# A change to a kernel

A Trainium2 kernel in raw Bass. Each change is traced through the code before it is run; then its result is given, and at the end why.

## The inputs

From the reference program:

~~~python
kernel_name = 'mk_metaformer_d4_conv_nhwc256_r4_afb31f'
~~~

The reference program's inputs, by name, type and shape:

~~~text
x: float32 [16, 16, 16, 64]
L0_conv_w1: float32 [64]
L0_conv_b1: float32 [1]
L0_conv_w2: float32 [64]
L0_conv_b2: float32 [1]
L0_conv_w3: float32 [64]
L0_conv_b3: float32 [1]
L0_ffn_attention_mask: float32 [8, 1, 1, 1024]
L0_ffn_wr: float32 [64, 1]
L0_ffn_br: float32 [1]
L0_ffn_w1: float32 [64, 256]
L0_ffn_b1: float32 [256]
L0_ffn_w2: float32 [256, 64]
L0_ffn_b2: float32 [64]
L1_conv_om_kernel: float32 [3, 3, 64, 27]
L1_conv_om_bias: float32 [27]
L1_conv_kernel: float32 [576, 64]
L1_conv_bias: float32 [64]
L1_ffn_gate_w: float32 [64, 8]
L1_ffn_gate_b: float32 [8]
L1_ffn_W1: float32 [8, 64, 128]
L1_ffn_b1: float32 [8, 128]
L1_ffn_W2: float32 [8, 128, 64]
L1_ffn_b2: float32 [8, 64]
L2_conv_W: float32 [64, 64]
L2_ffn_router_w: float32 [8, 64]
L2_ffn_w1: float32 [8, 64, 64]
L2_ffn_b1: float32 [8, 64]
L2_ffn_w2: float32 [8, 64, 64]
L2_ffn_b2: float32 [8, 64]
L3_conv_w: float32 [64, 64, 3, 3]
L3_conv_b: float32 [64]
L3_conv_u1: complex64 [64, 1, 1, 1]
L3_conv_u2: complex64 [1, 64, 1, 1]
L3_conv_u3: complex64 [1, 1, 3, 1]
L3_ffn_Wr: float32 [64, 8]
L3_ffn_br: float32 [8]
L3_ffn_ln_g: float32 [8, 64]
L3_ffn_ln_b: float32 [8, 64]
L3_ffn_W1: float32 [8, 64, 256]
L3_ffn_b1: float32 [8, 256]
L3_ffn_W2: float32 [8, 256, 64]
L3_ffn_b2: float32 [8, 64]
~~~

## The kernel

This version passes the check below. Parts that the changes do not touch are left out, as marked.

~~~python
from contextlib import ExitStack
import concourse.bass as bass
from concourse import mybir
F32 = mybir.dt.float32
F32R = mybir.dt.float32r
BF16 = mybir.dt.bfloat16
I32 = mybir.dt.int32
ALU = mybir.AluOpType
ACT = mybir.ActivationFunctionType
AX = mybir.AxisListType
P = 128
C = 64
# ... lines 13 to 16 left out
E = 8
NB = 8
# ... lines 19 to 30 left out
PAIRS = E // 2
# ... lines 32 to 35 left out
CREDIT = 2
# ... lines 37 to 49 left out
def metaformer(nc, a, out):
    ctx = ExitStack()
    with ctx:
# ... lines 53 to 56 left out
        banks = ctx.enter_context(nc.psum_tensor("banks", [P, 8, 512], F32))
        bank = [banks[:, i, :] for i in range(8)]
# ... lines 59 to 86 left out
        before = sb("before", [P, 2, PIX])
# ... lines 88 to 128 left out
        cwide_rows = sb("cwide", [P, PAIRS * BLK])
# ... lines 130 to 146 left out
        S = view(scratch, 0, (3, 2, BLK))
# ... lines 148 to 156 left out
        b2 = {3: sb("b2_3", [P, PAIRS]), 5: sb("b2_5", [P, PAIRS]), 7: sb("b2_7", [P, PAIRS])}
# ... lines 158 to 174 left out
        select = sb("select", [2 * E, PAIRS, P], F32R)
        cwide = cwide_rows[:].rearrange("p (j n) -> p j n", j=PAIRS)
# ... lines 177 to 235 left out
        v_ready = sem("v_ready")
# ... lines 237 to 249 left out
        block_done = sem("block_done")
# ... lines 251 to 271 left out
        wide_copied = sem("wide_copied")
# ... lines 273 to 298 left out
        tval_ready = sem("tval_ready")
# ... lines 300 to 371 left out
        def _(sp):
# ... lines 373 to 384 left out
            with sp.Fori(0, NB) as b:
                sp.wait_ge(block_done, b + (7 * NB + 1 + CREDIT))
# ... lines 387 to 637 left out
        def _(act):
# ... lines 639 to 652 left out
            def prep_router(b, s, u):
                act.wait_ge(v_turned, b + (NB * s + 1 + CREDIT))
# ... lines 655 to 854 left out
            def wide_out(p, j):
                act.wait_ge(wide_psum, p + 1)
                act.wait_ge(pair_used, p + 1)
                act.activation(cwide[:, j, :], bank[4][:, :], ACT.Copy).then_inc(wide_copied, 1)
# ... lines 859 to 867 left out
            def expert_stage(i, s, s_next, wrap):
                units = units_of(s)
                for u in range(2):
                    m = i * 2 + (MOE0[s] + u)
                    p = i * (2 * PAIRS) + (PAIR0[s] + u * PAIRS)
# ... lines 873 to 942 left out
        def _(pe):
            pe.sem_inc(v_turned, CREDIT)
# ... lines 945 to 1049 left out
            def gate_stage(i, s, s_next, wrap):
                for u in range(2):
                    b = i * 2 + u
                    (slot1 if u == 0 else slot3)(i + STEP0[s], bank[7])
                    if u == 0 or not wrap:
                        pe.wait_ge(vt_ready, b + 2)
                        pe.wait_ge(block_done, b + 2)
# ... lines 1057 to 1061 left out
            def topk_stage(i, s, s_next, wrap):
                for u in range(2):
                    b = i * 2 + u
                    pe.wait_ge(vt_ready, b + (NB * s + 1))
                    pe.wait_ge(block_done, b + (NB * s + 1))
# ... lines 1067 to 1071 left out
                    pe.wait_ge(h_ready, i * 4 + (2 * u + 2 + CREDIT))
# ... lines 1073 to 1076 left out
                    pe.wait_ge(block_done, b + (NB * s + CREDIT))
# ... lines 1078 to 1159 left out
            def deform_stage(i, s, s_next, wrap):
                for u in range(2):
# ... lines 1162 to 1182 left out
                    pe.wait_ge(block_done, b + (NB * s + CREDIT))
# ... lines 1184 to 1266 left out
            def second(i, u, s, q):
# ... lines 1268 to 1270 left out
                p = i * (2 * PAIRS) + (PAIR0[s] + u * PAIRS + j)
                opens = q == 0 or pair_of(s, units[q - 1][0]) != j
                closes = q + 1 == len(units) or pair_of(s, units[q + 1][0]) != j
                pe.wait_ge(h_ready, i * (2 * per) + (CHUNK0[s] + u * per + unit[-1] + 1 + CREDIT))
                if opens:
                    pe.wait_ge(pair_used, p + (PAIR_CREDIT - 1))
                for c in unit:
                    w = weight_of(s, c)
                    h = c % 2
                    y = bank[2 + j % 2][:, :] if s == 5 else bank[2 + j % 2][h * C:(h + 1) * C, :]
                    ins = pe.matmul(y, W2[s][:, w, :], hid[:, c % 4, :], start=opens, stop=closes, skip_group_check=True)
                    ins.then_inc(l2_done, 1)
            def turn_cw(m, p, u, at):
                pe.wait_ge(cw_ready, m + 1)
                pe.wait_ge(wide_copied, p + 1)
                for t in range(NT):
                    ins = pe.transpose(at[0:2 * E, t * P:(t + 1) * P], cw[u][:, t, :].bitcast(F32), ident[:])
                ins.then_inc(cw_turned, 1)
            def widen(m, p, j):
                if j == 0:
                    pe.wait_ge(cwt_ready, m + 1)
                else:
                    pe.wait_ge(wide_copied, p + 1)
                pe.matmul(bank[4][:, :], select[:, j, :], cwT[:], start=True, stop=True).then_inc(wide_psum, 1)
            def turn_back(b, m, s, u):
                pe.wait_ge(sum_ready, m + 1)
                pe.wait_ge(block_done, b + (NB * s + CREDIT))
                for t in range(NT):
                    ins = pe.matmul(bank[5][:, t * C:(t + 1) * C], summed[u][:, t * P:(t + 1) * P], fold[:],
                                    start=True, stop=True)
                ins.then_inc(out_psum, 1)
            def expert_early(s):
                if s == 7:
                    pe.wait_ge(xt_ready, 1)
                    pe.wait_ge(split_ready, SPLITS[s] - 3)
                else:
                    pe.wait_ge(vt_ready, NB * s + 1)
                first(0, 0, s, units_of(s)[0])
                pe.wait_ge(vt_ready, NB * s + 1)
                logits(MOE0[s], s, 0)
            def expert_start(s):
                if s == 3:
                    first(0, 0, s, (1,))
                    return
                if s == 5:
                    last_bias()
                if s == 7:
                    pe.wait_ge(split_ready, SPLITS[s])
                turn_cw(MOE0[s], PAIR0[s], 0, bank[4])
            def expert_stage(i, s, s_next, wrap):
                units = units_of(s)
                for u in range(2):
                    b = i * 2 + u
                    m = b + MOE0[s]
                    p = i * (2 * PAIRS) + (PAIR0[s] + u * PAIRS)
                    more = u == 0 or not wrap
                    for q, unit in enumerate(units):
                        j = pair_of(s, unit[0])
                        if q == 0 or pair_of(s, units[q - 1][0]) != j:
                            widen(m, p + j, j)
                        if q + 1 < len(units):
                            first(i, u, s, units[q + 1])
                        if q == 0 and more:
                            pe.wait_ge(vt_ready, b + (NB * s + 2))
                            pe.wait_ge(lg_ready, m + 1)
                            logits(m + 1, s, 1 - u)
                        second(i, u, s, q)
                        if s in STEP0 and q == 0:
                            if not more:
                                pe.wait_ge(vt_ready, NB * (s + 1) + 1)
                            (slot1 if u == 0 else slot3)(i + STEP0[s], bank[6])
                        if s in STEP0 and u == 0 and q == 2:
                            slot2(i + STEP0[s], bank[6])
                        if s == 7 and q == 5:
                            prep_ahead(turn_v, i, u, s, s_next, wrap)
                    if s in STEP0:
                        pe.wait_ge(ch_act, i * 3 + (3 * STEP0[s] + (4 if u == 0 else 5)))
                    if s != 7 and not (s == 3 and u == 1 and wrap):
                        prep_ahead(turn_v, i, u, s, s_next, wrap)
                    prep_ahead(turn_xn, i, u, s, s_next, wrap)
                    if more:
                        turn_cw(m + 1, p + PAIRS, 1 - u, bank[4])
                        if s == 7:
                            pe.wait_ge(xt_ready, b + 2)
                        first(i, u + 1, s, units[0])
                    elif s == 3:
                        attention_products(0)
                    elif s == 5:
                        pe.wait_ge(wide_copied, p + (PAIRS + 1))
                        convolve(0, 0)
                    turn_back(b, m, s, u)
                    if s == 3 and not more:
                        pe.wait_ge(tval_ready, 1)
                        turn_v(1, s_next, 1)
            def attention_products(u):
                image = [slice(m * C, (m + 1) * C) for m in range(2)]
                for h in range(2):
                    for m in range(2):
                        ins = pe.matmul(bank[2 * u + m][:, h * PIX:(h + 1) * PIX], VM[u][image[m], h * P:(h + 1) * P],
                                        VM[u][image[m], :], start=True, stop=True)
                        if h:
                            ins.then_inc(e_psum, 1)
                for h in range(2):
                    for m in range(2):
                        ins = pe.matmul(bank[7 if m == 0 else 6][:, 256 + h * C:256 + (h + 1) * C],
                                        VM[u][image[m], h * P:(h + 1) * P], We[image[m], :], start=True, stop=True)
                ins.then_inc(t_psum, 1)
            def attention_stage(i, s, s_next, wrap):
                for u in range(2):
                    b = i * 2 + u
                    if u == 0 or not wrap:
                        pe.wait_ge(vt_ready, b + (NB * s + 2))
                        pe.wait_ge(tval_ready, b + 1)
                        pe.wait_ge(relu_ready, i * 4 + (2 * u + 2))
                        attention_products(1 - u)
                    pe.wait_ge(block_done, b + (NB * s + 1))
                    pe.wait_ge(sim_ready, b + 1)
                    pe.wait_ge(tval_ready, b + 1)
                    for j in range(2):
                        for m in range(2):
                            ins = pe.matmul(bank[4 + u][m * C:(m + 1) * C, 0:PIX], tval[u][:, 2 * m + j, :],
                                            sim[u][:, m, j * PIX:(j + 1) * PIX], start=(j == 0), stop=(j == 1),
                                            skip_group_check=True)
                    ins.then_inc(ya_psum, 1)
                    if u == 1 and wrap:
                        expert_early(s_next)
                    prep_ahead(prep, i, u, s, s_next, wrap)
                    pe.wait_ge(ya_ready, b + 1)
                    for h in range(2):
                        ins = pe.transpose(bank[4 + u][:, PIX + h * P:PIX + (h + 1) * P], ya[:, h * P:(h + 1) * P], ident[:])
                    ins.then_inc(y_ready, 1)
            def convolve(b, u):
                pe.wait_ge(vt_ready, b + (6 * NB + 1))
                pe.wait_ge(yt_ready, b + (NB - 1))
                for k in range(TAPS):
                    ins = pe.matmul(bank[4 + u][:, :], Ki_cols[:, k, :, :].rearrange("p j o -> p (j o)"),
                                    window(u, slice(0, 2), k), start=(k == 0), stop=(k == TAPS - 1))
                ins.then_inc(y_ready, 1)
            def conv_stage(i, s, s_next, wrap):
                for u in range(2):
                    b = i * 2 + u
                    if u == 0 or not wrap:
                        convolve(b + 1, 1 - u)
                    else:
                        expert_early(s_next)
                    prep_ahead(prep, i, u, s, s_next, wrap)
                    pe.wait_ge(yt_ready, b + (NB + 1))
                    pe.wait_ge(block_done, b + (NB * s + 1))
                    pe.matmul(bank[2 + u][:, PIX:PIX + 1], ones[0:C, 0:P], ones[0:C, 0:1], start=True, stop=True)
                    for t in range(NT):
                        ins = pe.matmul(bank[2 + u][:, t * C:(t + 1) * C], ct[:, t * P:(t + 1) * P], fold[:],
                                        start=True, stop=True)
                    ins.then_inc(y_turned, 1)
            prep(0, 0, 0)
            sigma_start()
            for s, stage in enumerate((gate_stage, topk_stage, deform_stage, expert_stage, attention_stage,
                                       expert_stage, conv_stage, expert_stage)):
                if s:
                    pe.wait_ge(block_done, NB * s + CREDIT)
                if s == 2:
                    deform_start(s)
                elif s in MOE:
                    expert_start(s)
                elif s == 0:
                    gate_start(s)
                elif s == 1:
                    pe.wait_ge(set_vec, 2)
                    prep(1, s, 1)
                trips(pe, s, stage)
        @block.vector
        def _(vec):
            steps = [0]
            def mark(ins):
                steps[0] += 1
                ins.then_inc(vec_step, 1)
            def settle():
                vec.wait_ge(vec_step, steps[0])
            def link(ins):
                mark(ins)
                settle()
            def rewind():
                if steps[0]:
                    settle()
                vec.sem_clear(vec_step)
                steps[0] = 0
            vec.sem_inc(block_done, CREDIT)
            vec.sem_inc(h_ready, CREDIT)
            vec.sem_inc(pair_used, PAIR_CREDIT)
            vec.sem_inc(wide_copied, 1)
            vec.sem_inc(s_ready, 3)
            def kernel_columns():
                vec.wait_ge(set_pe, 1)
                mark(vec.tensor_copy(Ki[:, 0:8, :].rearrange("i k o -> i (k o)"), bank[0][0:C, :]))
                mark(vec.tensor_copy(Ki[:, 8, :], bank[1][0:C, 0:C]))
                settle()
                vec.nop().then_inc(set_vec, 1)
            def gate_weights():
                vec.wait_ge(gate_loaded, 16 * (len(gate_loads[0]) + len(gate_loads[C])))
# ... lines 1469 to 1546 left out
            def prep_split(b, s, u):
# ... lines 1548 to 1557 left out
            def ahead(part, i, u, s, s_next, wrap):
                if u == 0 and s_next < 8:
                    b, s2 = i * 2 + 2 - wrap, s_next
                elif u == 1 and not wrap:
                    b, s2 = i * 2 + 3, s
                elif s_next in EARLY:
                    b, s2 = 1, s_next
                else:
                    return
                if part is prep_stats:
                    part(b, s2)
                else:
                    part(b, s2, u)
            def split_behind(i, u, s, s_next, wrap):
                if u == 0:
                    prep_split(i * 2 + 1, s, 1)
                elif wrap:
                    prep_split(0, s_next, 0)
                else:
                    prep_split(i * 2 + 2, s, 0)
            def xblock(b):
                return X[:, bass.ds(b * NT, NT), :]
            def gate_stage(i, s, s_next, wrap):
                for u in range(2):
# ... lines 1582 to 1599 left out
                    ahead(prep_stats, i, u, s, s_next, wrap)
# ... lines 1601 to 1614 left out
                    ins.then_inc(block_done, 1)
                    vec.wait_ge(block_done, b + (1 + CREDIT))
                    ahead(prep_norm, i, u, s, s_next, wrap)
                    rewind()
            def topk_stage(i, s, s_next, wrap):
                for u in range(2):
                    b = i * 2 + u
                    ahead(prep_stats, i, u, s, s_next, wrap)
# ... lines 1623 to 1639 left out
                    ahead(prep_norm, i, u, s, s_next, wrap)
# ... lines 1641 to 1644 left out
                    vec.tensor_tensor(xblock(b), XV[:], tmp[:], ALU.add).then_inc(block_done, 1)
                    rewind()
                    vec.wait_ge(block_done, b + (NB * s + 1 + CREDIT))
# ... lines 1648 to 1687 left out
            def deform_start(s):
# ... lines 1689 to 1692 left out
                prep_split(1, s, 1)
# ... lines 1694 to 1699 left out
            def deform_stage(i, s, s_next, wrap):
                for u in range(2):
# ... lines 1702 to 1704 left out
                    ahead = (i * 2 + 2 - wrap, s_next, 0) if u == 0 else (i * 2 + 3 - wrap, s_next, 1)
# ... lines 1706 to 1709 left out
                    prep_stats(*ahead[0:2])
# ... lines 1711 to 1715 left out
                    prep_norm(*ahead)
# ... lines 1717 to 1720 left out
                    prep_split(*ahead)
# ... lines 1722 to 1736 left out
                    vec.tensor_tensor(xblock(b), xblock(b), bank[1][:, PIX:2 * PIX].rearrange("p (t c) -> p t c", t=NT),
                                      ALU.add).then_inc(block_done, 1)
                    if more:
                        product(10)
                    rewind()
                    vec.wait_ge(block_done, b + (NB * s + 1 + CREDIT))
            def wide(ap):
                return ap.rearrange("p (t o) -> p t o", o=1).to_broadcast([P, NT, E])
            def choose(m, s):
                vec.wait_ge(logits_ready, m + 1)
                raw = bank[7][:, 0:NT * E].rearrange("p (t e) -> p t e", t=NT)
                if s != 5:
                    link(vec.tensor_tensor(sc[:], raw, bg[s][:].rearrange("p (o e) -> p o e", o=1).to_broadcast([P, NT, E]),
                                           ALU.add))
                    raw = sc[:]
                link(vec.tensor_reduce(mx[:], raw, AX.X, ALU.max))
                link(vec.tensor_tensor(lg[:], raw, wide(mx[:]), ALU.subtract))
                if s == 3:
                    vec.nop().then_inc(lg_ready, 1)
                link(vec.scalar_tensor_tensor(sc[:], lg[:], 0.0, prio[:], ALU.is_equal, ALU.mult))
                link(vec.tensor_reduce(mx[:], sc[:], AX.X, ALU.max))
                link(vec.tensor_tensor(oh1[:], sc[:], wide(mx[:]), ALU.is_equal))
                link(vec.scalar_tensor_tensor(l2[:], oh1[:], -1e30, lg[:], ALU.mult, ALU.add))
                link(vec.tensor_reduce(m2[:], l2[:], AX.X, ALU.max))
                if s != 3:
                    vec.nop().then_inc(lg_ready, 1)
                link(vec.tensor_tensor(oh2[:], l2[:], wide(m2[:]), ALU.is_equal))
                link(vec.tensor_tensor(sc[:], oh2[:], prio[:], ALU.mult))
                link(vec.tensor_reduce(mx[:], sc[:], AX.X, ALU.max))
                link(vec.tensor_tensor(oh2[:], sc[:], wide(mx[:]), ALU.is_equal))
            def weigh(m, s, u):
                vec.wait_ge(ex_ready, m + 1)
                if s == 3:
                    mark(vec.tensor_reduce(zz[:], ex[:], AX.X, ALU.add))
                    link(vec.tensor_tensor(oh1[:], oh1[:], oh2[:], ALU.add))
                    mark(vec.reciprocal(zz[:], zz[:]))
                    link(vec.tensor_tensor(oh1[:], oh1[:], ex[:], ALU.mult))
                else:
                    mark(vec.tensor_scalar(zz[:], ex2[:], 1.0, None, ALU.add))
                    link(vec.tensor_tensor(oh2[:], oh2[:], wide(ex2[:]), ALU.mult))
                    mark(vec.reciprocal(zz[:], zz[:]))
                    link(vec.tensor_tensor(oh1[:], oh1[:], oh2[:], ALU.add))
                link(vec.tensor_tensor(cwf[:], oh1[:], wide(zz[:]), ALU.mult))
                link(vec.tensor_copy(cw[u][:, :, 0:E], cwf[:]))
                vec.tensor_tensor(cw[u][:, :, E:2 * E], cwf[:], cw[u][:, :, 0:E].bitcast(F32), ALU.subtract).then_inc(cw_ready, 1)
            def weight(i, j, s, u):
                per = MOE[s]
                last = max(c for c in range(per) if pair_of(s, c) == j)
                p = i * (2 * PAIRS) + (PAIR0[s] + u * PAIRS + j)
                vec.wait_ge(l2_done, i * (2 * per) + (CHUNK0[s] + u * per + last + 1 + 4))
                vec.wait_ge(wide_copied, p + 2)
                vec.scalar_tensor_tensor(weighted[:] if j else summed[u][:], bank[2 + j % 2][:, :], b2[s][:, j:j + 1],
                                         cwide[:, j, :], ALU.add, ALU.mult).then_inc(pair_used, 1)
                if j:
                    vec.wait_ge(pair_used, p + (PAIR_CREDIT + 1))
                    add = vec.tensor_tensor(summed[u][:], summed[u][:], weighted[:], ALU.add)
                    if j < PAIRS - 1:
                        link(add)
                    else:
                        add.then_inc(sum_ready, 1)
            def expert_start(s):
                if s == 5:
                    last_bias()
                if s != 3:
                    weigh(MOE0[s], s, 0)
                rewind()
            def expert_stage(i, s, s_next, wrap):
                for u in range(2):
                    b = i * 2 + u
                    m = b + MOE0[s]
                    more = u == 0 or not wrap
                    ahead(prep_stats, i, u, s, s_next, wrap)
                    if more:
                        choose(m + 1, s)
                    weight(i, 0, s, u)
                    if s == 5:
                        link(vec.tensor_tensor(xblock(b), xblock(b), V[u][:], ALU.add))
                    ahead(prep_values, i, u, s, s_next, wrap)
                    if more and s != 3:
                        weigh(m + 1, s, 1 - u)
                    weight(i, 1, s, u)
                    ahead(prep_token, i, u, s, s_next, wrap)
                    weight(i, 2, s, u)
                    if more and s == 3:
# ... lines 1821 to 1826 stand in the diff
                    vec.tensor_tensor(xblock(b), xblock(b), bank[5][:, 0:NT * C].rearrange("p (t c) -> p t c", t=NT),
# ... lines 1828 to 1838 stand in the diff
                    ins = vec.tensor_tensor(tval[u][:, 2 * m:2 * m + 2, :],
                                            bank[7 if m == 0 else 6][:, 256:256 + P].rearrange("p (t c) -> p t c", t=2), inv, ALU.mult)
                ins.then_inc(tval_ready, 1)
            def scale_of(u):
                return inv2[u][:].rearrange("p (t o) -> p t o", o=1).to_broadcast([P, NT, C])
            def attention_stage(i, s, s_next, wrap):
                for u in range(2):
# ... lines 1846 to 1855 stand in the diff
                                           inv2[u][:].rearrange("p (h m o) -> p h m o", m=2, o=1).to_broadcast([P, 2, 2, C]), ALU.mult))
                    vec.tensor_tensor(xblock(b), xblock(b), tmp[:], ALU.add).then_inc(block_done, 1)
                    ahead(prep_split, i, u, s, s_next, wrap)
                    rewind()
                    vec.wait_ge(block_done, b + (NB * s + 1 + CREDIT))
            def conv_stage(i, s, s_next, wrap):
                for u in range(2):
                    b = i * 2 + u
                    vec.wait_ge(y_ready, b + (NB + 1))
                    vec.wait_ge(sig_ready, 1)
                    vec.tensor_scalar(ct[:], bank[4 + u][:, :], invsig[:, 0:1], c6b[:, 0:1], ALU.mult, ALU.add).then_inc(yt_ready, 1)
                    ahead(prep_stats, i, u, s, s_next, wrap)
# ... lines 1868 to 1877 stand in the diff
            prep_stats(0, 0)
            prep_norm(0, 0, 0)
            kernel_columns()
            gate_weights()
            prep_split(0, 0, 0)
            rewind()
            for s, stage in enumerate((gate_stage, topk_stage, deform_stage, expert_stage, attention_stage,
                                       expert_stage, conv_stage, expert_stage)):
                if s == 2:
                    deform_start(s)
                elif s in MOE:
                    expert_start(s)
                else:
                    if s == 1:
                        later_weights()
                    if s == 0:
                        vec.wait_ge(x1_loaded, 16)
                    if s < 2:
                        prep_stats(1, s)
                        if s == 0:
                            constants()
                        prep_norm(1, s, 1)
                        rewind()
                trips(vec, s, stage)
_SPLIT = {"L3_conv_u1": "u1", "L3_conv_u2": "u2", "L3_conv_u3": "u3"}
_UNUSED = ("L0_ffn_attention_mask",)
def kernel(**inputs):
    import numpy as _np
    import concourse.bacc as _bacc
    from concourse import mybir as _mybir
    from concourse.bass_utils import run_bass_kernel_spmd as _run
    nc = _bacc.Bacc("TRN2", target_bir_lowering=False, num_devices=1)
    arrays, args = {}, {}
    for name, value in inputs.items():
        if name in _UNUSED:
            continue
        v = _np.ascontiguousarray(value)
        if name in _SPLIT:
            name = _SPLIT[name]
            v = v.reshape(-1).view(_np.float32).reshape(-1, 2)
        arrays[f"in_{name}"] = v
        args[name] = nc.dram_tensor(f"in_{name}", v.shape, _mybir.dt.from_np(v.dtype), kind="ExternalInput").ap()
    out = nc.dram_tensor("out_0", inputs["x"].shape, _mybir.dt.float32, kind="ExternalOutput").ap()
    metaformer(nc, args, out)
    r = _run(nc, [arrays], core_ids=[0])
    return r.results[0]["out_0"]
~~~

## The check

Each version is built for the chip and then run in the instruction-level simulator with its race detector on. The run must end, and the outputs must be finite and agree with the reference within bounds. A version can fail by a data race, a semaphore race, a deadlock, NaN or inf, wrong values, a read of memory that it has not written, or a refusal by the build. The simulator fills memory that was never written with NaN and refuses most reads of bytes that still belong to an earlier tile.

## Change 1, to the kernel above

~~~diff
--- before.py
+++ after.py
@@ -1821,6 +1821,7 @@
                         weigh(m + 1, s, 1 - u)
                     weight(i, 3, s, u)
                     if s == 3 and not more:
+                        attention_norms(0)
                         attention_values(0, 0)
                     ahead(prep_split, i, u, s, s_next, wrap)
                     vec.wait_ge(out_psum, m + 1)
@@ -1828,11 +1829,12 @@
                                       ALU.add).then_inc(block_done, 1)
                     rewind()
                     vec.wait_ge(block_done, b + (NB * s + 1 + CREDIT))
-            def attention_values(b, u):
+            def attention_norms(u):
                 link(vec.tensor_tensor(tmp[:], V[u][:], V[u][:], ALU.mult))
                 link(vec.tensor_reduce(ssq[:], tmp[:], AX.X, ALU.add))
                 link(vec.tensor_scalar(ssq[:], ssq[:], 1e-12, None, ALU.max))
                 link(vec.reciprocal(inv2[u][:], ssq[:]))
+            def attention_values(b, u):
                 vec.wait_ge(t_psum, b + 1)
                 for m in range(2):
                     inv = inv2[u][:].rearrange("p (h m o) -> p h m o", m=2, o=1)[:, :, m].to_broadcast([P, 2, C])
@@ -1846,10 +1848,12 @@
                     b = i * 2 + u
                     ahead(prep_stats, i, u, s, s_next, wrap)
                     if u == 0 or not wrap:
-                        attention_values(b + 1, 1 - u)
+                        attention_norms(1 - u)
                     else:
                         choose(MOE0[s_next], s_next)
                     ahead(prep_norm, i, u, s, s_next, wrap)
+                    if u == 0 or not wrap:
+                        attention_values(b + 1, 1 - u)
                     vec.wait_ge(y_ready, b + 1)
                     turned = bank[4 + u][:, PIX:2 * PIX].rearrange("p (h m c) -> p h m c", h=2, m=2)
                     link(vec.tensor_tensor(tmp[:].rearrange("p (m h) c -> p h m c", m=2), turned,
@@ -1868,10 +1872,10 @@
                     if u == 1 and wrap:
                         choose(MOE0[s_next], s_next)
                     ahead(prep_norm, i, u, s, s_next, wrap)
+                    ahead(prep_split, i, u, s, s_next, wrap)
                     vec.wait_ge(y_turned, b + (NB + 1))
                     vec.tensor_tensor(xblock(b), xblock(b), bank[2 + u][:, 0:PIX].rearrange("p (t c) -> p t c", t=NT),
                                       ALU.add).then_inc(block_done, 1)
-                    ahead(prep_split, i, u, s, s_next, wrap)
                     rewind()
                     vec.wait_ge(block_done, b + (NB * s + 1 + CREDIT))
             vec.wait_ge(x0_loaded, 16)
~~~

### Trace

1. The hunks, in order.
 - Expert stage: `attention_norms(0)` is put before `attention_values(0, 0)`.
 - Definition split: `attention_norms(u)` keeps the four ops on `V[u]`, `tmp`, `ssq` and `inv2[u]`; `attention_values` keeps the `t_psum` wait, the reads of banks 7 and 6 at columns 256 up, and `tval_ready`.
 - Attention stage: norms stay ahead of `ahead(prep_norm, ...)`; values move behind it.
 - Conv stage: `prep_split` moves ahead of the `y_turned` wait and the residual add.

2. Does the expert hunk alter anything? At s=3, last u=1, Vector runs norms(0) then values(0, 0): the same sequence as before. `link` still settles the `reciprocal` before `inv2[0]` is read. This closes.

3. Are the new reads valid in the attention stage? Trip b=0, u=0: norms(1) writes `inv2[1]` through `link`; `prep_norm` for block 2 is for unit 0; values(1, 1) reads `inv2[1]` and writes `tval[1]`. Trip b=1, u=1: norms(0) for block 2 reads `V[0]`, made in trip 0. Last trip b=7: neither call runs, and `choose` stays put. Values no longer touch `tmp` or `ssq`, so later reuse of those by `prep_norm` harms nothing on the printed lines; its body is left out.

4. Can the wait hang? Values in trip b wait for `t_psum` at b+2. TensorE issues `attention_products(1 - u)` at the start of its trip b, after `vt_ready`, `tval_ready` b+1 and `relu_ready`. The printed lines need nothing from values of block b+1 there. No cycle is visible.

5. Are banks 7 and 6 still private while Vector reads them? Products of the next trip wait for `tval_ready` at the previous value, so they cannot overwrite columns 256 up early. The other user to test is the V turning: `prep_ahead(prep, i, u, s, s_next, wrap)`, which TensorE issues in trip b after the `ya_psum` matmuls. Its body is left out, so its bank must come from its callers.

6. The expert stage gives the bank. With `s == 3` at the wrap, `turn_v` is excluded from its usual place, and after `attention_products(0)` and `turn_back` stand `pe.wait_ge(tval_ready, 1)` and `turn_v(1, s_next, 1)`. `tval_ready` is the increment of Vector's read of banks 7 and 6. That turn therefore waits for Vector to finish with those banks. In the STEP0 stages, `slot1`/`slot3` use `bank[6]`, and `pe.wait_ge(ch_act, ...)` stands before `prep_ahead(turn_v, ...)`, which fits turning into bank 6. The columns may be other than 256 up, but the bank is apparently the same.

7. What ordered the turn with the read in the attention stage before? Vector order: values(b+1) read the banks, then `prep_norm` published the V that the turn needs (`v_ready` is declared; its wait is in left-out lines). So the turn followed the reads by data dependence. Now, with b=0: norms(1), `prep_norm(2, 4, 0)`, then values(1, 1). TensorE in trip 0 issues products(1), waits `sim_ready` 1 and `tval_ready` 1 (values of block 0, already done in stage 3), does the ya matmuls, then `prep`. No printed wait asks for `tval_ready` 2. TensorE can write bank 6 while Vector's m=1 `tensor_tensor` reads bank 6 columns 256 to 383. A middle trip b=4 is the same: `tval_ready` 5 waited, 6 needed. In the last trip values are skipped, so nothing overlaps.

8. Do disjoint columns save it? The Trainium skill's PSUM page says accesses of two engines to one bank and quadrant collide whichever columns they touch, and that nothing stalls them. So disjoint columns do not close this.

9. Conv hunk: does the early `prep_split` hang or race? TensorE issues `prep_ahead(prep, ...)` before `yt_ready` and the `y_turned` matmuls, and `ct` was already produced earlier by Vector, so the turns do not need the later add. The expert stage likewise splits before its `out_psum` wait. The added ops precede `rewind`, which settles `vec_step`. `prep_split`'s own waits are left out; no printed line makes them depend on this block's `block_done`.

10. Weighing: the norms split and the conv move close on printed lines as far as they reach. The moved read of banks 7 and 6 loses the order that `prep_norm` gave against the V turning, and the only printed guard for that bank, `tval_ready`, is one short in the attention stage. A PSUM bank conflict is forecast, subject to the left-out body of `prep`.

Verdict before the run: it fails with a data race (chance of passing: 32 in 100).

### Result

The version failed with a data race.

~~~text
PsumBankConflict: PSUM bank conflict (core 0): PE WRITE(banks) and the earlier DVE READ(banks) both use PSUM bank 6, partitions 0-31, and nothing orders them: the earlier instruction is DVE instruction #1263 and engine PE is only synchronized with DVE instructions through #1261.
Prior Instruction I-7870 : DVE TensorTensor out=[dt.float32@tval1_set+128:[[256, 128], [1, 128]]] in=[dt.float32@banks_set+3328:[[4096, 128], [1, 128]], dt.float32@inv21_set+1:[[4, 128], [2, 2], [0, 64]]] op=AluOpType.mult  update:S[tval_ready]++1
Current Instruction I-4939 :  PE Matmult wait:S[v_ready]>=R[PE_tmp_4936] out=[dt.float32@banks_set+3072:[[4096, 128], [1, 128]]] in=[dt.float32@ident_set:[[128, 128], [1, 128]], dt.float32@V0_set:[[256, 128], [1, 128]]] start_tensor_calc=True stop_tensor_calc=True is_transpose=True tile_size=(128, 128) tile_position=(0, 0) 
~~~

## Trying a fix

Step 7 found it: DVE #1263 is the m=1 read for `tval[1]`, bank 6 from column 256; the PE transpose of `V0` waits only for `v_ready`, which reaches #1261. `prep` must wait for `tval_ready` at `b + 2`; that keeps the moved call.

~~~diff
--- before.py
+++ after.py
@@ -1395,4 +1395,6 @@
                     if u == 1 and wrap:
                         expert_early(s_next)
+                    else:
+                        pe.wait_ge(tval_ready, b + 2)
                     prep_ahead(prep, i, u, s, s_next, wrap)
                     pe.wait_ge(ya_ready, b + 1)
~~~

Block 0 gives `tval_ready` 1 and trip b gives b + 2, so the wait covers exactly the read in question; trip 7 skips it, having waited for 8. Vector needs only `t_psum` b + 2 there, issued earlier, and reaches `y_ready` afterwards, so no cycle shows. The next increment follows products issued after this wait. The left-out bodies of `prep_norm` and `prep_split`, above all in the conv hunk, remain the risk. Chance of passing: 83 in 100.

The patched version passed the check.

The run confirms that the wait at `b + 2` closes the conflict without a deadlock in the simulator; the patched version was not run on a chip. It cures the fault. Both moves stay, but the overlap of `prep` with `attention_values` in trips 0 to 6 is given up. That `prep` issues the `V0` turn was a guess at left-out lines. The conv hunk was not tested alone.

## Why change 1 failed

The rule comes from the PSUM page of the Trainium skill: two engines that use one bank and quadrant must be ordered, whatever their columns. Before the change, Vector's program order put the read ahead of `prep_norm`, so the wait for the published V also covered the read.

A chip is exposed too: the page says that such an overlap raises `PSUM_COLLISION` and that colliding reads mostly return wrong data.

The trace in hindsight. Step 7 decided it, and its counts hold against the code: 1 waited and 2 needed at b=0, 5 and 6 at b=4. Step 8 rightly kept disjoint columns from closing the matter. One sentence of step 6 is too wide: it says that in the STEP0 stages `slot1`/`slot3` use `bank[6]`, but the printed `gate_stage`, which also indexes `STEP0[s]`, passes `bank[7]`; the expert stage passes `bank[6]`. The forecast does not rest on it.

Steps 5 to 7 inferred the bank and the `v_ready` order, because the bodies of `prep`, `turn_v` and `prep_norm` are left out; the message bears both out. The doubt in step 9 over the conv move is settled for the simulator, since the patched version keeps that move and passed.

To carry over. When a PSUM read is moved behind the step that publishes data for another engine, check whether that publication was the only order between the read and that engine's next write to the same bank, and count the remaining waits.
